# A change to a kernel

A Trainium2 kernel in raw Bass. Each change is traced through the code before it is run; then its result is given, and at the end why.

## The inputs

The reference program's inputs, by name, type and shape:

~~~text
L0_attn_x: float32 [4, 1024, 128]
L0_attn_Wqkv_w: float32 [384, 128]
L0_attn_Wqkv_b: float32 [384]
L0_attn_gn_w: float32 [128]
L0_attn_gn_b: float32 [128]
L0_attn_out_w: float32 [128, 128]
L0_attn_out_b: float32 [128]
L0_ffn_router_w: float32 [16, 128]
L0_ffn_bias: float32 [16]
L0_ffn_gate_w: float32 [16, 128, 128]
L0_ffn_up_w: float32 [16, 128, 128]
L0_ffn_down_w: float32 [16, 128, 128]
L0_ffn_sh_gate_w: float32 [128, 256]
L0_ffn_sh_up_w: float32 [128, 256]
L0_ffn_sh_down_w: float32 [256, 128]
~~~

## The kernel

This version passes the check below. Parts that the changes do not touch are left out, as marked.

~~~python
from contextlib import ExitStack
import concourse.bass as bass
from concourse import mybir
F32 = mybir.dt.float32
F32R = mybir.dt.float32r
ALU = mybir.AluOpType
ACT = mybir.ActivationFunctionType
AX = mybir.AxisListType
P = 128
HEAD = 4
EPS = 1e-5
GROUPS, PER_GROUP = 4, 4
TOP_GROUPS, TOP_K = 2, 4
ROUTED_SCALE = 2.5
SHARED = 2
BLOCK = 512
TILES = BLOCK // P
NEAR_ZERO = 2.0 ** -24
TAKEN = -2.0 ** 126
FIRSTS = (3.0e38, 2.5e38, 2.0e38, 1.5e38)
def macaron_kernel(nc, x, Wqkv_w, Wqkv_b, gn_w, gn_b, out_w, out_b, router_w, bias,
                   gate_w, up_w, down_w, sh_gate_w, sh_up_w, sh_down_w, out):
    BATCH, SEQ, D = x.shape
    E = router_w.shape[0]
    UNITS = SHARED + E
    PAIR = 2 * UNITS
    BT = SEQ // P
    NBLK = BATCH * SEQ // BLOCK
    STEPS = 2 * NBLK
    PAIRS = STEPS // 2
    LAST = PAIRS - 1
    ATT0, ATT1 = 2, BATCH + 2
    LAG = 4
    TS = 2
    SLOTS = 4
    ESEM = 4
    CSEM = 2
    AHEAD = 10
    ROUTE_OPS = 20
    CONSTS = 11
    IDENT_AT = 4
    ATT_OPS = 20
    ATT_ACT = 9
    assert D == P and BT * P == SEQ and NBLK == 2 * BATCH and E == GROUPS * PER_GROUP
    x_v = x.rearrange("b (p j) d -> b p j d", j=BT)
    out_v = out.rearrange("b (p h j) d -> b h p j d", h=2, j=TILES)
    ctx = ExitStack()
    with ctx:
        def sb(name, shape, dt=F32):
            return ctx.enter_context(nc.sbuf_tensor(name, shape, dt))
        def pb(name):
            return ctx.enter_context(nc.psum_tensor(name, [P, 512], F32))
        def sem(name):
            return ctx.enter_context(nc.semaphore(name))
        X = sb("X", [P, BATCH * BT, P])
# ... lines 56 to 58 left out
        XT = sb("XT", [P, BLOCK])
        XT_hi = sb("XT_hi", [P, 2, BLOCK], F32R)
        XT_lo = sb("XT_lo", [P, 2, BLOCK], F32R)
        S = sb("S", [P, 2, BLOCK])
        T = sb("T", [P, TS, BLOCK])
        A = sb("A", [P, SLOTS, BLOCK])
        A_hi = sb("A_hi", [P, SLOTS, BLOCK], F32R)
        A_lo = sb("A_lo", [P, SLOTS, BLOCK], F32R)
        CB = sb("CB", [P, E, BLOCK])
        YT = sb("YT", [P, BLOCK])
# ... lines 69 to 74 left out
        XN = sb("XN", [P, TILES, P])
# ... lines 76 to 96 left out
        CT = sb("CT", [E * TILES, P])
        ones = sb("ones", [P, P])
# ... lines 99 to 101 left out
        before = sb("before", [P, TILES, GROUPS, GROUPS])
# ... lines 103 to 105 left out
        RT = sb("RT", [P, E])
# ... lines 107 to 117 left out
        gw = sb("gw", [P, 1])
        gb = sb("gb", [P, 1])
# ... lines 120 to 125 left out
        XA = sb("XA", [P, BT, P + 1])
        XAT = sb("XAT", [P, BT, P])
        GS = sb("GS", [P, P + 1])
# ... lines 129 to 136 left out
        AT = sb("AT", [P, P + 1])
        Am = sb("Am", [P, P])
        quad = sb("quad", [P, P])
        chvar = sb("chvar", [P, 1])
        chmean = sb("chmean", [P, 1])
        dev = sb("dev", [P, 1])
        dev2 = sb("dev2", [P, 1])
        gvar = sb("gvar", [P, 1])
        gmean = sb("gmean", [P, 1])
        grstd = sb("grstd", [P, 1])
        gsc1 = sb("gsc1", [P, 1])
        gms = sb("gms", [P, 1])
        gsh = sb("gsh", [P, 1])
        z1 = sb("z1", [P, 1])
        zb = sb("zb", [P, P])
        ATs = sb("ATs", [P, P])
        Bm = P1
        brow = Mf
        gateP = [pb("gateP0"), pb("gateP1")]
        upP = [pb("upP0"), pb("upP1")]
        yP = pb("yP")
        prepP = pb("prepP")
        backP = pb("backP")
        attP = pb("attP")
        combT = nc.dram_tensor("combT", [STEPS, E, BLOCK], F32, kind="Internal").ap()
# ... lines 162 to 172 left out
        y_copied, y_back, x_updated = sem("y_copied"), sem("y_back"), sem("x_updated")
        stats_seq, rstd_ready, xn_ready = sem("stats_seq"), sem("rstd_ready"), sem("xn_ready")
        xt_done, xt_hi_ready, xt_lo_ready = sem("xt_done"), sem("xt_hi_ready"), sem("xt_lo_ready")
        xt_ready = sem("xt_ready")
        logits_done, silu_route, route_seq = sem("logits_done"), sem("silu_route"), sem("route_seq")
        norm_seq = sem("norm_seq")
        z_ready, row_added = sem("z_ready"), sem("row_added")
        ct_done, ct_ready, ct_stored = sem("ct_done"), sem("ct_ready"), sem("ct_stored")
        cb_in = [sem(f"cb_in{i}") for i in range(E // CSEM)]
        stored = sem("stored")
        att_seq = sem("att_seq")
        att_pow = sem("att_pow")
        att_pe = sem("att_pe")
        att_act = sem("att_act")
        xa_ready = sem("xa_ready")
        attended = sem("attended")
        block = ctx.enter_context(nc.Block())
        def gate_left(step, w):
            if w < SHARED:
                return silu_done, UNITS * step + w + 1
            return gate_weighted, E * step + w - SHARED + 1
        @block.sync
        def _(sp):
            sp.dma_start(X[:, 0:TILES, :], x_v[0][:, 0:TILES, :]).then_inc(x_first, 16)
            sp.dma_start(R_in[:, :], router_w).then_inc(router_in, 16)
            sp.dma_start(ebias[:, :], bias.unsqueeze(0).broadcast_to([P, E])).then_inc(ebias_in, 16)
            for i, w in enumerate((sh_gate_w, sh_up_w)):
                sp.dma_start(W_in[:, 0:SHARED, i, :],
# ... lines 201 to 203 left out
            for g in range(E // ESEM):
# ... lines 205 to 208 left out
                if g == 0:
                    sp.dma_start(X[:, TILES:BT, :], x_v[0][:, TILES:BT, :]).then_inc(x_second, 16)
            for b in range(1, BATCH):
                sp.dma_start(X[:, b * BT:(b + 1) * BT, :], x_v[b]).then_inc(x_rest, 16)
            for dst, src in ((Wq[:, 0:P], Wqkv_w[0:P]),
                             (Wq[:, P:P + 1], Wqkv_b[0:P].unsqueeze(1)),
# ... lines 215 to 223 left out
            def spread_weights(t, first):
                sp.wait_ge(ct_ready, t + 1)
                sp.dma_start(combT[bass.ds(t, 1)].rearrange("o e (j p) -> (o e j) p", p=P),
                             CT[:, :]).then_inc(ct_stored, 16)
                sp.wait_ge(ct_stored, 16 * (t + 1))
                for g in range(E // CSEM):
                    if not first:
                        sp.wait_ge(gate_weighted, E * (t - 1) + (g + 1) * CSEM)
                    src = combT[bass.ds(t, 1), g * CSEM:(g + 1) * CSEM, :]
                    sp.dma_start(CB[:, g * CSEM:(g + 1) * CSEM, :],
                                 src.broadcast_to([P, CSEM, BLOCK])).then_inc(cb_in[g], 16)
            def store(t):
                sp.wait_ge(x_updated, t + 1)
                blk = t - NBLK
                dst = out_v[bass.ds(blk // 2, 1), bass.ds(blk % 2, 1)]
                sp.dma_start(dst.rearrange("b h p j d -> (b h p) j d"),
                             X[:, bass.ds(blk * TILES, TILES), :]).then_inc(stored, 16)
# ... lines 241 to 249 left out
        def _(pool):
            def split_low(unit):
                pool.wait_ge(w_hi_done, unit + 1)
                pool.tensor_tensor(W_lo[:, unit, :, :], W_in[:, unit, :, :],
                                   W_hi[:, unit, :, :].bitcast(F32),
                                   ALU.subtract).then_inc(w_lo_done, 1)
            def split_activations(n, slot):
                pool.wait_ge(high_done, n + 1)
                pool.tensor_tensor(A_lo[:, slot, :], A[:, slot, :], A_hi[:, slot, :].bitcast(F32),
                                   ALU.subtract).then_inc(low_done, 1)
            def step_rstd(t):
                pool.wait_ge(stats_seq, 4 * (t + 1))
                pool.tensor_tensor(rstd[:, :], vareps[:, :], half[:, 0:TILES],
                                   ALU.pow).then_inc(rstd_ready, 1)
                pool.wait_ge(rstd_ready, 2 * t + 1)
                pool.tensor_tensor(shift[:, :], nmean[:, :], rstd[:, :], ALU.mult).then_inc(rstd_ready, 1)
            def next_low(t, q):
                pool.wait_ge(xt_hi_ready, t + 1)
                pool.tensor_tensor(XT_lo[:, q, :], XT[:, :], XT_hi[:, q, :].bitcast(F32),
                                   ALU.subtract).then_inc(xt_lo_ready, 1)
            pool.memset(ident[:, :], 0.0).then_inc(const_seq, 1)
            pool.memset(half[:, :], -0.5).then_inc(const_seq, 1)
            pool.memset(ones[:, :], 1.0).then_inc(const_seq, 1)
            pool.wait_ge(const_seq, 3)
            pool.affine_select(out=ident[:, :], in_=ident[:, :], compare_op=ALU.not_equal, fill=1.0,
# ... lines 275 to 292 left out
            def pair(p, first, attention, last):
                n = PAIR * p
                for u in range(PAIR):
                    w, s = u % UNITS, u // UNITS
                    early = first and s == 0
                    if early and u < 3:
                        split_low(2 * SHARED + 2 * u)
                        split_low(2 * SHARED + 2 * u + 1)
                    if early and w == 1:
                        step_rstd(1)
                    if w == 13 and not last:
                        step_rstd(2 * p + s + 2)
                    if w == (7 if early else 2) and not (last and s == 1):
                        next_low(2 * p + s + 1, (s + 1) % 2)
                    if attention and u == 3:
                        pool.wait_ge(att_seq, ATT_OPS * (p - ATT0) + 4)
                        pool.tensor_tensor(arstd[:, :], avar[:, :], half[:, :],
                                           ALU.pow).then_inc(att_pow, 1)
                        pool.wait_ge(att_pow, 3 * (p - ATT0) + 1)
                        pool.tensor_tensor(ashift[:, :], anmean[:, :], arstd[:, :],
                                           ALU.mult).then_inc(att_pow, 1)
                    if attention and u == 27:
                        pool.wait_ge(att_seq, ATT_OPS * (p - ATT0) + 15)
                        pool.tensor_tensor(grstd[:, :], gvar[:, :], half[:, 0:1],
                                           ALU.pow).then_inc(att_pow, 1)
                    if attention and u == 34:
                        pool.wait_ge(att_seq, ATT_OPS * (p - ATT0) + 20)
                    if not (first and u == 0):
                        split_activations(n + u - 1, (u - 1) % SLOTS)
                    if attention and u == 34:
                        for g in range(BT // TILES):
                            xb = X[:, bass.ds((p - ATT0) * BT + g * TILES, TILES), :]
                            pool.tensor_tensor(xb, xb, brow[:, :].unsqueeze(1).broadcast_to([P, TILES, P]),
                                               ALU.add).then_inc(row_added, 1)
            for unit in range(2 * SHARED):
                split_low(unit)
            pool.wait_ge(route_seq, ROUTE_OPS)
            pair(0, True, False, False)
            for p in range(1, ATT0):
                pair(p, False, False, False)
# ... lines 333 to 339 left out
        def _(pe):
            def product(dst, hi_w, lo_w, hi_x, lo_x, start, stop):
                pe.matmul(dst, hi_w, hi_x, start=start, stop=False)
                pe.matmul(dst, lo_w, hi_x, start=False, stop=False)
                return pe.matmul(dst, hi_w, lo_x, start=False, stop=stop)
            def down(n, u, t):
                w = u % UNITS
                if w == 0 and not (isinstance(t, int) and t == 0):
                    pe.wait_ge(y_copied, t)
                pe.wait_ge(low_done, n + u + 1)
                product(yP[:, :], W_hi[:, w, 2, :], W_lo[:, w, 2, :], A_hi[:, u % SLOTS, :],
                        A_lo[:, u % SLOTS, :], w == 0, w == UNITS - 1).then_inc(down_done, 1)
            def transpose_back(t):
                pe.wait_ge(y_copied, t + 1)
                for j in range(TILES):
                    mm = pe.transpose(backP[:, j * P:(j + 1) * P], YT[:, j * P:(j + 1) * P], ident[:, :])
                mm.then_inc(y_back, 1)
            def transpose_next(t):
                pe.wait_ge(xn_ready, 2 * (t + 1))
                if not (isinstance(t, int) and t == 0):
                    pe.wait_ge(ct_ready, t)
                for j in range(TILES):
                    mm = pe.transpose(prepP[:, j * P:(j + 1) * P], XN[:, j, :], ident[:, :])
                mm.then_inc(xt_done, 1)
            def logits(t):
                pe.wait_ge(xt_ready, t + 1)
                for j in range(TILES):
                    mm = pe.matmul(prepP[:, j * E:(j + 1) * E], XT[:, j * P:(j + 1) * P], RT[:, :],
                                   start=True, stop=True)
                mm.then_inc(logits_done, 1)
            def transpose_weights(t):
                pe.wait_ge(route_seq, ROUTE_OPS * (t + 1))
                pe.transpose(prepP[:, 0:P], comb[:, :], ident[:, :]).then_inc(ct_done, 1)
            def attention_stage(u, b):
                v = ATT_OPS * b
                if u == 9:
                    pe.wait_ge(xa_ready, b + 1)
                    for j in range(BT):
                        mm = pe.matmul(attP[:, 0:P + 1], XA[:, j, 0:P], XA[:, j, :],
                                       start=(j == 0), stop=(j == BT - 1))
                    mm.then_inc(att_pe, 1)
                if u in (9, 12):
                    g = (u - 9) // 3
                    if g == 0:
                        pe.wait_ge(x_updated, 2 * (b + ATT0))
                    else:
                        pe.wait_ge(att_act, ATT_ACT * b + 2)
                    for j in range(TILES):
                        mm = pe.transpose(backP[:, j * P:(j + 1) * P], XA[:, g * TILES + j, 0:P], ident[:, :])
                    mm.then_inc(att_pe, 1)
                if u == 13:
                    pe.wait_ge(att_act, ATT_ACT * b + 4)
                    pe.matmul(attP[:, 0:P], GS[:, 0:P], WvT[:, :], start=True, stop=True)
                    pe.matmul(attP[:, P:2 * P], s_row[:, :], WvT[:, :], start=True, stop=True)
                    pe.matmul(attP[:, 2 * P:3 * P], s_row[:, :], ident[:, :],
                              start=True, stop=True).then_inc(att_pe, 1)
                if u == 16:
                    pe.wait_ge(att_seq, v + 8)
                    pe.matmul(attP[:, 0:P], WkT[:, :], P1[:, :], start=True, stop=True).then_inc(att_pe, 1)
                if u == 18:
                    pe.wait_ge(att_seq, v + 10)
                    pe.matmul(attP[:, 0:P + 1], Mm[:, :], Wq[:, :], start=True, stop=True)
                    pe.matmul(attP[:, 2 * P:3 * P], Wq[:, 0:P], Mm[:, :],
                              start=True, stop=True).then_inc(att_pe, 1)
                if u == 20:
                    pe.wait_ge(att_act, ATT_ACT * b + 7)
                    pe.matmul(attP[:, 0:P + 1], Am[:, :], Gc[:, :], start=True, stop=True).then_inc(att_pe, 1)
                if u == 23:
                    pe.wait_ge(att_seq, v + 12)
                    pe.matmul(attP[:, 2 * P:2 * P + 1], blkm[:, :], chmean[:, :],
                              start=True, stop=True).then_inc(att_pe, 1)
                if u == 26:
                    pe.wait_ge(att_seq, v + 14)
                    pe.matmul(attP[:, 3 * P:3 * P + 1], blkm[:, :], dev2[:, :],
                              start=True, stop=True).then_inc(att_pe, 1)
                if u == 31:
                    pe.wait_ge(att_act, ATT_ACT * b + 8)
                    pe.wait_ge(att_seq, v + 19)
                    pe.matmul(attP[:, 0:P], ATs[:, :], WoT[:, :], start=True, stop=True)
                    pe.matmul(attP[:, P:2 * P], zb[:, :], WoT[:, :], start=True, stop=True).then_inc(att_pe, 1)
                if u == 34:
                    pe.wait_ge(att_act, ATT_ACT * b + 9)
                    pe.wait_ge(att_seq, v + 20)
                    pe.wait_ge(x_updated, 2 * (b + ATT0) + 1)
                    for g, bank in enumerate((attP, backP)):
                        for j in range(TILES):
                            mm = pe.matmul(bank[:, j * P:(j + 1) * P], XAT[:, g * TILES + j, :], Bm[:, :],
                                           start=True, stop=True)
                        mm.then_inc(att_pe, 1)
            def pair(p, first, attention, last, after=False):
                n, t0 = PAIR * p, 2 * p
                for u in range(PAIR + (LAG if last else 0)):
                    w, s = u % UNITS, u // UNITS
                    if u < PAIR:
                        if first and u < UNITS:
                            if u < AHEAD:
                                pe.wait_ge(w_lo_done, u + 1)
                            else:
                                pe.wait_ge(w_lo_late, u + 1 - AHEAD)
                        if w == 0:
                            pe.wait_ge(xt_lo_ready, t0 + s + 1)
                        left = gate_left(t0 + (u - 2) // UNITS, (u - 2) % UNITS)
                        for i, (dst, done, left) in enumerate(((gateP[u % 2], gate_done, left),
                                                               (upP[u % 2], up_done, (mul_done, n + u - 1)))):
                            if not (first and u < 2):
                                pe.wait_ge(*left)
                            product(dst[:, :], W_hi[:, w, i, :], W_lo[:, w, i, :], XT_hi[:, s, :],
                                    XT_lo[:, s, :], True, True).then_inc(done, 1)
                    if not (first and u < LAG):
                        down(n, u - LAG, t0 + (u - LAG) // UNITS)
                    if w == 6 and not (first and s == 0):
                        if attention and s == 1:
                            pe.wait_ge(att_act, ATT_ACT * (p - ATT0) + 5)
                        if s == 0 and after:
                            pe.wait_ge(attended, 2 * (p - ATT0 + 1))
                        transpose_back(t0 + s - 1)
                    if first and u == 1:
                        transpose_weights(0)
                    if first and u == 6:
                        pe.wait_ge(small_in, 16 * 10)
                        for i, matrix in enumerate((Wk_in, Wv_in, Wo_in)):
                            mm = pe.transpose(attP[:, i * P:(i + 1) * P], matrix[:, :], ident[:, :])
                        mm.then_inc(setup_psum, 1)
                    early = first and s == 0
                    if early and w == 5:
                        transpose_next(1)
                    if not (last and s >= 1):
                        if w == (7 if early else 1):
                            logits(t0 + s + 1)
                        if w == (16 if early else 11):
                            transpose_weights(t0 + s + 1)
                    if w == 17 and not last:
                        transpose_next(t0 + s + 2)
                    if attention:
                        attention_stage(u, p - ATT0)
# ... lines 475 to 490 left out
        def _(act):
            def split_high(unit):
                if unit == 0:
                    act.wait_ge(w_in[0], 48)
                if unit >= SHARED and (unit - SHARED) % ESEM == 0:
                    act.wait_ge(w_in[1 + (unit - SHARED) // ESEM], 48)
                act.copy(W_hi[:, unit, :, :], W_in[:, unit, :, :]).then_inc(w_hi_done, 1)
            def copy_y(t):
                act.wait_ge(down_done, UNITS * (t + 1))
                act.copy(YT[:, :], yP[:, :]).then_inc(y_copied, 1)
            def normalise(t, blk, part):
                act.wait_ge(rstd_ready, 2 * (t + 1))
                for j in range(part * TILES // 2, (part + 1) * TILES // 2):
                    ins = act.activation(XN[:, j, :], X[:, bass.ds(blk * TILES + j, 1), :]
                                         .rearrange("p o d -> p (o d)"), ACT.Identity,
                                         scale=rstd[:, j:j + 1], bias=shift[:, j:j + 1])
                ins.then_inc(xn_ready, 1)
            def next_full(t):
                act.wait_ge(xt_done, t + 1)
                if not (isinstance(t, int) and t == 0):
                    act.wait_ge(xt_lo_ready, t)
                act.copy(XT[:, :], prepP[:, :]).then_inc(xt_ready, 1)
            def next_high(t, q):
                act.wait_ge(xt_ready, t + 1)
                act.copy(XT_hi[:, q, :], XT[:, :]).then_inc(xt_hi_ready, 1)
            def route_silu(t):
                act.wait_ge(route_seq, ROUTE_OPS * t + 2)
                act.activation(sil[:, :, :], lg[:, :, :], ACT.Silu).then_inc(silu_route, 1)
            def copy_weights(t):
                act.wait_ge(ct_done, t + 1)
                if not (isinstance(t, int) and t == 0):
                    act.wait_ge(ct_stored, 16 * t)
                act.copy(CT[:, :], prepP[0:E * TILES, 0:P]).then_inc(ct_ready, 1)
            def attention_stage(u, b):
                if 4 <= u < 8:
                    if u == 4:
                        act.wait_ge(att_pow, 3 * b + 2)
                    for j in range(2 * (u - 4), 2 * (u - 3)):
                        ins = act.activation(XA[:, j, 0:P], X[:, bass.ds(b * BT + j, 1), :]
                                             .rearrange("p o d -> p (o d)"), ACT.Identity,
                                             scale=arstd[:, j:j + 1], bias=ashift[:, j:j + 1])
                    if u == 7:
                        ins.then_inc(xa_ready, 1)
                if u == 10:
                    act.wait_ge(att_pe, 12 * b + 1)
                    act.copy(GS[:, :], attP[:, 0:P + 1]).then_inc(att_act, 1)
                if u == 11:
                    act.wait_ge(att_act, ATT_ACT * b + 1)
                    act.activation(s_row[:, :], ones[:, :], ACT.Identity,
                                   scale=GS[:, P:P + 1]).then_inc(att_act, 1)
                    act.activation(Gn[:, :], attP[:, 0:P], ACT.Identity,
                                   scale=1.0 / SEQ).then_inc(att_act, 1)
                if u in (10, 13):
                    g = (u - 10) // 3
                    act.wait_ge(att_pe, 12 * b + 2 + g)
                    act.copy(XAT[:, g * TILES:(g + 1) * TILES, :], backP[:, :]).then_inc(att_act, 1)
                if u == 19:
                    act.wait_ge(att_pe, 12 * b + 6)
                    act.copy(AT[:, :], attP[:, 0:P + 1]).then_inc(att_act, 1)
                    act.copy(Am[:, :], attP[:, 2 * P:3 * P]).then_inc(att_act, 1)
                if u == 29:
                    act.wait_ge(att_act, ATT_ACT * b + 7)
                    act.wait_ge(att_seq, ATT_OPS * b + 16)
                    act.activation(ATs[:, :], AT[:, 0:P], ACT.Identity,
                                   scale=gsc1[:, :]).then_inc(att_act, 1)
                if u == 32:
                    act.wait_ge(att_pe, 12 * b + 10)
                    act.copy(Bm[:, :], attP[:, 0:P]).then_inc(att_act, 1)
            def pair(p, first, attention, last):
                n, t0 = PAIR * p, 2 * p
                for u in range(PAIR + (LAG + 1 if last else 0)):
                    w, s = u % UNITS, u // UNITS
                    if w == LAG and not (first and s == 0):
                        copy_y(t0 + s - 1)
                    if u < PAIR:
                        act.wait_ge(gate_done, n + u + 1)
                        if w < SHARED:
                            if not (first and u < 2):
                                act.wait_ge(mul_done, n + u - 1)
                            dst = S[:, u % 2, :]
                        else:
                            dst = gateP[u % 2][:, :]
                        act.activation(dst, gateP[u % 2][:, :], ACT.Silu).then_inc(silu_done, 1)
                    if first and u == 1:
                        copy_weights(0)
                    if first and u == 7:
                        act.wait_ge(setup_psum, 2)
                        for i, matrix in enumerate((WkT, WvT, WoT)):
                            act.copy(matrix[:, :], attP[:, i * P:(i + 1) * P]).then_inc(setup_sb, 1)
                    if first and u + AHEAD < UNITS:
                        split_high(u + AHEAD)
                    if u <= PAIR and not (first and u == 0):
                        v = u - 1
                        act.wait_ge(mul_done, n + v + 1)
                        if not (first and v < SLOTS):
                            act.wait_ge(down_done, n + v + 1 - SLOTS)
                        act.copy(A_hi[:, v % SLOTS, :], A[:, v % SLOTS, :]).then_inc(high_done, 1)
                    early = first and s == 0
                    if early and w in (2, 3):
                        normalise(1, 1, w - 2)
                    if not (last and s >= 1):
                        if w == (6 if early else 0):
                            next_full(t0 + s + 1)
                        if w == (6 if early else 1):
                            next_high(t0 + s + 1, (s + 1) % 2)
                        if w == (9 if early else 3):
                            route_silu(t0 + s + 1)
                        if w == (17 if early else 12):
                            copy_weights(t0 + s + 1)
                    if w in (14, 16) and not last:
                        normalise(t0 + s + 2, 2 * ((p + 1) % BATCH) + s, w // 2 - 7)
                    if attention:
                        attention_stage(u, p - ATT0)
            act.wait_ge(const_seq, 2)
            act.activation(warm[:, :], half[:, 0:1], ACT.Silu)
            normalise(0, 0, 0)
            normalise(0, 0, 1)
# ... lines 608 to 625 left out
        def _(dve):
            def merge_stats(seq, base, halves, nmean_out, var_out, tmp):
                dve.wait_ge(seq, base + 1)
                dve.tensor_tensor(tmp[:, 0, :], halves[:, :, 1], halves[:, :, 4], ALU.add)
                dve.tensor_tensor(tmp[:, 1, :], halves[:, :, 1], halves[:, :, 4], ALU.subtract)
                dve.tensor_tensor(tmp[:, 2, :], halves[:, :, 2], halves[:, :, 5], ALU.add).then_inc(seq, 1)
                dve.wait_ge(seq, base + 2)
                dve.tensor_scalar(nmean_out, tmp[:, 0, :], -0.5, None, ALU.mult)
                dve.scalar_tensor_tensor(tmp[:, 3, :], tmp[:, 1, :], 0.25, tmp[:, 1, :], ALU.mult, ALU.mult)
                dve.tensor_scalar(tmp[:, 4, :], tmp[:, 2, :], 1.0 / P, EPS, ALU.mult,
                                  ALU.add).then_inc(seq, 1)
                dve.wait_ge(seq, base + 3)
                dve.tensor_tensor(var_out, tmp[:, 3, :], tmp[:, 4, :], ALU.add).then_inc(seq, 1)
            def split_low(unit):
                dve.wait_ge(w_hi_done, unit + 1)
                dve.tensor_tensor(W_lo[:, unit, :, :], W_in[:, unit, :, :],
                                  W_hi[:, unit, :, :].bitcast(F32), ALU.subtract).then_inc(w_lo_late, 1)
            def stats(t, blk):
                for j in range(TILES):
                    ins = dve.bn_stats(bst[:, j, :], X[:, bass.ds(blk * TILES + j, 1), :]
                                       .rearrange("p o d -> p (o d)"))
                ins.then_inc(stats_seq, 1)
                merge_stats(stats_seq, 4 * t, bst, nmean[:, :], vareps[:, :], parts)
            G16 = TILES * GROUPS
            comb_v = comb[:, 0:E * TILES].rearrange("p (e j) -> p j e", j=TILES)
            def route(t, part):
                base = ROUTE_OPS * t
                sel4 = sel[:, :, :].rearrange("p t (g i) -> p (t g) i", i=PER_GROUP)
                if part == 0:
# ... lines 655 to 660 left out
                    dve.scalar_tensor_tensor(lg[:, :, :].rearrange("p t e -> p (t e)"), near_f, NEAR_ZERO,
                                             flat, ALU.mult, ALU.add).then_inc(route_seq, 1)
                    dve.wait_ge(route_seq, base + 2)
                    dve.reciprocal(rcl[:, :, :], lg[:, :, :]).then_inc(route_seq, 1)
                if part == 1:
                    dve.wait_ge(silu_route, t + 1)
                    dve.wait_ge(route_seq, base + 3)
                    dve.tensor_tensor(score[:, :, :], sil[:, :, :], rcl[:, :, :],
                                      ALU.mult).then_inc(route_seq, 1)
                    dve.wait_ge(route_seq, base + 4)
                    dve.tensor_tensor(sel[:, :, :], score[:, :, :],
                                      ebias[:, :].unsqueeze(1).broadcast_to([P, TILES, E]), ALU.add).then_inc(route_seq, 1)
                if part == 2:
                    dve.wait_ge(route_seq, base + 5)
                    dve.tensor_tensor(hi2[:, :, :], sel4[:, :, 0:2], sel4[:, :, 2:4],
                                      ALU.max).then_inc(route_seq, 1)
                    dve.tensor_tensor(pairs3[:, :, 0:2], sel4[:, :, 0:2], sel4[:, :, 2:4],
                                      ALU.add).then_inc(route_seq, 1)
                    dve.wait_ge(route_seq, base + 6)
                    dve.tensor_tensor(pairs3[:, :, 2], hi2[:, :, 0], hi2[:, :, 1],
                                      ALU.add).then_inc(route_seq, 1)
                    dve.wait_ge(route_seq, base + 8)
                    dve.tensor_reduce(gsc[:, :, :].rearrange("p t g -> p (t g)"), pairs3[:, :, :],
# ... lines 684 to 732 left out
            def residual(t, blk):
                dve.wait_ge(y_back, t + 1)
                xb = X[:, bass.ds(blk * TILES, TILES), :].rearrange("p j d -> p (j d)")
                dve.scalar_tensor_tensor(xb, backP[:, :], 0.5, xb, ALU.mult,
                                         ALU.add).then_inc(x_updated, 1)
            def attention_stage(u, b):
                v = ATT_OPS * b
                if u < 3:
                    if u == 0:
                        dve.wait_ge(x_updated, 2 * b + 2)
                    for j in range(3 * u, min(3 * u + 3, BT)):
                        ins = dve.bn_stats(ast[:, j, :], X[:, bass.ds(b * BT + j, 1), :]
# ... lines 745 to 748 left out
                if u == 11:
                    dve.wait_ge(att_act, ATT_ACT * b + 1)
                    dve.tensor_scalar(Gc[:, P:P + 1], GS[:, P:P + 1], 1.0 / SEQ, None,
                                      ALU.mult).then_inc(att_seq, 1)
                    dve.tensor_scalar(nmu[:, :], GS[:, P:P + 1], -1.0 / SEQ / SEQ, None,
                                      ALU.mult).then_inc(att_seq, 1)
                if u == 14:
                    dve.wait_ge(att_pe, 12 * b + 4)
                    dve.wait_ge(att_seq, v + 6)
                    dve.scalar_tensor_tensor(P1[:, :], bvb[:, :], GS[:, P:P + 1], attP[:, 0:P],
                                             ALU.mult, ALU.add)
                    dve.scalar_tensor_tensor(rv[:, :], bvb[:, :], float(SEQ), attP[:, P:2 * P],
                                             ALU.mult, ALU.add).then_inc(att_seq, 1)
                    dve.scalar_tensor_tensor(Gc[:, 0:P], attP[:, 2 * P:3 * P], nmu[:, :], Gn[:, :],
                                             ALU.mult, ALU.add).then_inc(att_seq, 1)
                if u == 17:
                    dve.wait_ge(att_pe, 12 * b + 5)
                    dve.scalar_tensor_tensor(Mf[:, :], rv[:, :], bk[:, :], attP[:, 0:P],
                                             ALU.mult, ALU.add).then_inc(att_seq, 1)
                    dve.wait_ge(att_seq, v + 9)
                    dve.tensor_tensor(Mm[:, :], Mf[:, :], blk1[:, :], ALU.mult).then_inc(att_seq, 1)
                if u == 21:
                    dve.wait_ge(att_pe, 12 * b + 7)
                    dve.wait_ge(att_act, ATT_ACT * b + 7)
                    dve.tensor_tensor(quad[:, :], attP[:, 0:P], AT[:, 0:P], ALU.mult).then_inc(att_seq, 1)
                    dve.tensor_tensor(chmean[:, :], attP[:, P:P + 1], AT[:, P:P + 1],
                                      ALU.add).then_inc(att_seq, 1)
                if u == 24:
                    dve.wait_ge(att_seq, v + 12)
                    dve.tensor_reduce(chvar[:, :], quad[:, :], AX.X, ALU.add)
                    dve.wait_ge(att_pe, 12 * b + 8)
                    dve.tensor_copy(gmean[:, :], attP[:, 2 * P:2 * P + 1])
                    dve.tensor_tensor(dev[:, :], chmean[:, :], attP[:, 2 * P:2 * P + 1],
                                      ALU.subtract).then_inc(att_seq, 1)
                    dve.wait_ge(att_seq, v + 13)
                    dve.scalar_tensor_tensor(dev2[:, :], dev[:, :], dev[:, :], chvar[:, :],
                                             ALU.mult, ALU.add).then_inc(att_seq, 1)
                if u == 27:
                    dve.wait_ge(att_pe, 12 * b + 9)
                    dve.tensor_scalar(gvar[:, :], attP[:, 3 * P:3 * P + 1], EPS, None,
                                      ALU.add).then_inc(att_seq, 1)
                if u == 29:
                    dve.wait_ge(att_pow, 3 * b + 3)
                    dve.tensor_tensor(gsc1[:, :], grstd[:, :], gw[:, :], ALU.mult).then_inc(att_seq, 1)
                    dve.wait_ge(att_seq, v + 16)
                    dve.tensor_tensor(gms[:, :], gmean[:, :], gsc1[:, :], ALU.mult).then_inc(att_seq, 1)
                    dve.wait_ge(att_seq, v + 17)
                    dve.tensor_tensor(gsh[:, :], gb[:, :], gms[:, :], ALU.subtract).then_inc(att_seq, 1)
                    dve.wait_ge(att_seq, v + 18)
                    dve.scalar_tensor_tensor(z1[:, :], AT[:, P:P + 1], gsc1[:, :], gsh[:, :],
                                             ALU.mult, ALU.add).then_inc(z_ready, 1)
                    dve.wait_ge(z_ready, b + 1)
                    dve.tensor_scalar(zb[:, :], ones[:, :], z1[:, :], None, ALU.mult).then_inc(att_seq, 1)
                if u == 33:
                    dve.wait_ge(att_pe, 12 * b + 10)
                    dve.wait_ge(att_act, ATT_ACT * b + 9)
                    dve.tensor_tensor(brow[:, :], attP[:, P:2 * P], bob[:, :], ALU.add).then_inc(att_seq, 1)
                if u == 35:
                    for g, bank in enumerate((attP, backP)):
                        xb = X[:, bass.ds(b * BT + g * TILES, TILES), :].rearrange("p j d -> p (j d)")
                        dve.wait_ge(att_pe, 12 * b + 11 + g)
                        dve.wait_ge(row_added, 2 * b + 1 + g)
                        dve.tensor_tensor(xb, bank[:, :], xb, ALU.add).then_inc(attended, 1)
            def weight(t, u, w):
                e = w - SHARED
                if e % CSEM == 0:
                    dve.wait_ge(cb_in[e // CSEM], 16 * (t + 1))
                dve.tensor_tensor(T[:, u % TS, :], gateP[u % 2][:, :], CB[:, e, :],
                                  ALU.mult).then_inc(gate_weighted, 1)
            def pair(p, first, attention, last):
                n, t0 = PAIR * p, 2 * p
                for u in range(PAIR):
                    w, s = u % UNITS, u // UNITS
                    early = first and s == 0
                    if w in ((13, 14) if early else (7, 8)) and not (last and s == 1):
                        dve.wait_ge(route_seq, ROUTE_OPS * (t0 + s + 1) + (16 if w in (7, 13) else 17))
                    dve.wait_ge(silu_done, n + u + 1)
                    if w < SHARED:
                        gated = S[:, u % 2, :]
                    else:
                        weight(t0 + s, u, w)
                        gated = T[:, u % TS, :]
                        dve.wait_ge(gate_weighted, E * (t0 + s) + w - SHARED + 1)
                    dve.wait_ge(up_done, n + u + 1)
                    if not (first and u < SLOTS):
                        dve.wait_ge(low_done, n + u + 1 - SLOTS)
                    dve.tensor_tensor(A[:, u % SLOTS, :], upP[u % 2][:, :], gated,
                                      ALU.mult).then_inc(mul_done, 1)
                    if w == 7 and not (first and s == 0):
                        residual(t0 + s - 1, 2 * ((p - 1 + s) % BATCH) + (1 - s))
                    if early and w == 0:
                        dve.wait_ge(x_second, 16)
                        stats(1, 1)
                    if not (last and s == 1):
                        at = 6 if early else 0
                        if at + 2 <= w < at + 10:
                            route(t0 + s + 1, w - at - 2)
                    if w == 12 and not last:
                        if early:
                            dve.wait_ge(x_rest, 16 * (BATCH - 1))
                        dve.wait_ge(mul_done, n + u + 1)
                        stats(t0 + s + 2, 2 * ((p + 1) % BATCH) + s)
                    if first and u + AHEAD < UNITS:
                        split_low(u + AHEAD)
                    if first and u == PAIR - 1:
                        dve.tensor_scalar(blkm[:, :], blk1[:, :], 1.0 / HEAD, None,
                                          ALU.mult).then_inc(attended, 2)
                    if attention:
                        attention_stage(u, p - ATT0)
            dve.memset(comb[:, :], 0.0)
            for i, first_value in enumerate(FIRSTS):
                dve.memset(masked[:, :, i], first_value)
            dve.wait_ge(x_first, 16)
            stats(0, 0)
            dve.wait_ge(xt_hi_ready, 1)
            dve.tensor_tensor(XT_lo[:, 0, :], XT[:, :], XT_hi[:, 0, :].bitcast(F32),
                              ALU.subtract).then_inc(xt_lo_ready, 1)
            dve.wait_ge(ebias_in, 16)
            dve.wait_ge(const_seq, CONSTS)
            for part in range(8):
                if part in (5, 6):
                    dve.wait_ge(route_seq, 16 if part == 5 else 17)
                route(0, part)
            pair(0, True, False, False)
# ... lines 873 to 880 left out
_INS = ["L0_attn_x", "L0_attn_Wqkv_w", "L0_attn_Wqkv_b", "L0_attn_gn_w", "L0_attn_gn_b",
        "L0_attn_out_w", "L0_attn_out_b", "L0_ffn_router_w", "L0_ffn_bias", "L0_ffn_gate_w",
        "L0_ffn_up_w", "L0_ffn_down_w", "L0_ffn_sh_gate_w", "L0_ffn_sh_up_w", "L0_ffn_sh_down_w"]
_OUTS = [((4, 1024, 128), "float32")]
def kernel(**inputs):
# ... lines 886 to 891 left out
    for name in _INS:
        a = _np.ascontiguousarray(inputs[name])
        arrays[f"in_{name}_dram"] = a
        args.append(nc.dram_tensor(f"in_{name}_dram", a.shape, _mybir.dt.from_np(a.dtype), kind="ExternalInput").ap())
    for i, (shape, dtype) in enumerate(_OUTS):
        dt = _mybir.dt.from_np(_np.dtype(dtype))
        args.append(nc.dram_tensor(f"out_{i}_dram", shape, dt, kind="ExternalOutput").ap())
# ... lines 899 to 903 left out
~~~

## The check

Each version is built for the chip and then run in the instruction-level simulator with its race detector on. The run must end, and the outputs must be finite and agree with the reference within bounds. A version can fail by a data race, a semaphore race, a deadlock, NaN or inf, wrong values, a read of memory that it has not written, or a refusal by the build. The simulator fills memory that was never written with NaN and refuses most reads of bytes that still belong to an earlier tile.

## Change 1, to the kernel above

~~~diff
--- before.py
+++ after.py
@@ -39,8 +39,8 @@
     ROUTE_OPS = 20
     CONSTS = 11
     IDENT_AT = 4
-    ATT_OPS = 20
-    ATT_ACT = 9
+    ATT_OPS = 16
+    ATT_ACT = 11
     assert D == P and BT * P == SEQ and NBLK == 2 * BATCH and E == GROUPS * PER_GROUP
     x_v = x.rearrange("b (p j) d -> b p j d", j=BT)
     out_v = out.rearrange("b (p h j) d -> b h p j d", h=2, j=TILES)
@@ -142,12 +142,9 @@
         dev = sb("dev", [P, 1])
         dev2 = sb("dev2", [P, 1])
         gvar = sb("gvar", [P, 1])
-        gmean = sb("gmean", [P, 1])
+        dmean = sb("dmean", [P, 1])
         grstd = sb("grstd", [P, 1])
         gsc1 = sb("gsc1", [P, 1])
-        gms = sb("gms", [P, 1])
-        gsh = sb("gsh", [P, 1])
-        z1 = sb("z1", [P, 1])
         zb = sb("zb", [P, P])
         ATs = sb("ATs", [P, P])
         Bm = P1
@@ -176,7 +173,7 @@
         xt_ready = sem("xt_ready")
         logits_done, silu_route, route_seq = sem("logits_done"), sem("silu_route"), sem("route_seq")
         norm_seq = sem("norm_seq")
-        z_ready, row_added = sem("z_ready"), sem("row_added")
+        row_added = sem("row_added")
         ct_done, ct_ready, ct_stored = sem("ct_done"), sem("ct_ready"), sem("ct_stored")
         cb_in = [sem(f"cb_in{i}") for i in range(E // CSEM)]
         stored = sem("stored")
@@ -300,30 +297,30 @@
                         split_low(2 * SHARED + 2 * u + 1)
                     if early and w == 1:
                         step_rstd(1)
-                    if w == 13 and not last:
+                    if w == 14 and not last:
                         step_rstd(2 * p + s + 2)
                     if w == (7 if early else 2) and not (last and s == 1):
                         next_low(2 * p + s + 1, (s + 1) % 2)
-                    if attention and u == 3:
+                    if attention and u == 4:
                         pool.wait_ge(att_seq, ATT_OPS * (p - ATT0) + 4)
                         pool.tensor_tensor(arstd[:, :], avar[:, :], half[:, :],
                                            ALU.pow).then_inc(att_pow, 1)
                         pool.wait_ge(att_pow, 3 * (p - ATT0) + 1)
                         pool.tensor_tensor(ashift[:, :], anmean[:, :], arstd[:, :],
                                            ALU.mult).then_inc(att_pow, 1)
-                    if attention and u == 27:
+                    if attention and u == 28:
                         pool.wait_ge(att_seq, ATT_OPS * (p - ATT0) + 15)
                         pool.tensor_tensor(grstd[:, :], gvar[:, :], half[:, 0:1],
                                            ALU.pow).then_inc(att_pow, 1)
-                    if attention and u == 34:
-                        pool.wait_ge(att_seq, ATT_OPS * (p - ATT0) + 20)
                     if not (first and u == 0):
                         split_activations(n + u - 1, (u - 1) % SLOTS)
-                    if attention and u == 34:
-                        for g in range(BT // TILES):
-                            xb = X[:, bass.ds((p - ATT0) * BT + g * TILES, TILES), :]
-                            pool.tensor_tensor(xb, xb, brow[:, :].unsqueeze(1).broadcast_to([P, TILES, P]),
-                                               ALU.add).then_inc(row_added, 1)
+                    if attention and u in (33, 34):
+                        g = u - 33
+                        if g == 0:
+                            pool.wait_ge(att_seq, ATT_OPS * (p - ATT0 + 1))
+                        xb = X[:, bass.ds((p - ATT0) * BT + g * TILES, TILES), :]
+                        pool.tensor_tensor(xb, xb, brow[:, :].unsqueeze(1).broadcast_to([P, TILES, P]),
+                                           ALU.add).then_inc(row_added, 1)
             for unit in range(2 * SHARED):
                 split_low(unit)
             pool.wait_ge(route_seq, ROUTE_OPS)
@@ -412,20 +409,21 @@
                     pe.wait_ge(att_seq, v + 14)
                     pe.matmul(attP[:, 3 * P:3 * P + 1], blkm[:, :], dev2[:, :],
                               start=True, stop=True).then_inc(att_pe, 1)
-                if u == 31:
-                    pe.wait_ge(att_act, ATT_ACT * b + 8)
-                    pe.wait_ge(att_seq, v + 19)
+                if u == 30:
+                    pe.wait_ge(att_act, ATT_ACT * b + 10)
                     pe.matmul(attP[:, 0:P], ATs[:, :], WoT[:, :], start=True, stop=True)
                     pe.matmul(attP[:, P:2 * P], zb[:, :], WoT[:, :], start=True, stop=True).then_inc(att_pe, 1)
-                if u == 34:
-                    pe.wait_ge(att_act, ATT_ACT * b + 9)
-                    pe.wait_ge(att_seq, v + 20)
-                    pe.wait_ge(x_updated, 2 * (b + ATT0) + 1)
-                    for g, bank in enumerate((attP, backP)):
-                        for j in range(TILES):
-                            mm = pe.matmul(bank[:, j * P:(j + 1) * P], XAT[:, g * TILES + j, :], Bm[:, :],
-                                           start=True, stop=True)
-                        mm.then_inc(att_pe, 1)
+                if u in (33, 34):
+                    g, bank = u - 33, (attP, backP)[u - 33]
+                    if g == 0:
+                        pe.wait_ge(att_act, ATT_ACT * b + 11)
+                        pe.wait_ge(att_seq, v + 16)
+                    else:
+                        pe.wait_ge(x_updated, 2 * (b + ATT0) + 1)
+                    for j in range(TILES):
+                        mm = pe.matmul(bank[:, j * P:(j + 1) * P], XAT[:, g * TILES + j, :], Bm[:, :],
+                                       start=True, stop=True)
+                    mm.then_inc(att_pe, 1)
             def pair(p, first, attention, last, after=False):
                 n, t0 = PAIR * p, 2 * p
                 for u in range(PAIR + (LAG if last else 0)):
@@ -522,14 +520,14 @@
                     act.wait_ge(ct_stored, 16 * t)
                 act.copy(CT[:, :], prepP[0:E * TILES, 0:P]).then_inc(ct_ready, 1)
             def attention_stage(u, b):
-                if 4 <= u < 8:
-                    if u == 4:
+                if 5 <= u < 9:
+                    if u == 5:
                         act.wait_ge(att_pow, 3 * b + 2)
-                    for j in range(2 * (u - 4), 2 * (u - 3)):
+                    for j in range(2 * (u - 5), 2 * (u - 4)):
                         ins = act.activation(XA[:, j, 0:P], X[:, bass.ds(b * BT + j, 1), :]
                                              .rearrange("p o d -> p (o d)"), ACT.Identity,
                                              scale=arstd[:, j:j + 1], bias=ashift[:, j:j + 1])
-                    if u == 7:
+                    if u == 8:
                         ins.then_inc(xa_ready, 1)
                 if u == 10:
                     act.wait_ge(att_pe, 12 * b + 1)
@@ -549,11 +547,14 @@
                     act.copy(AT[:, :], attP[:, 0:P + 1]).then_inc(att_act, 1)
                     act.copy(Am[:, :], attP[:, 2 * P:3 * P]).then_inc(att_act, 1)
                 if u == 29:
-                    act.wait_ge(att_act, ATT_ACT * b + 7)
-                    act.wait_ge(att_seq, ATT_OPS * b + 16)
+                    act.wait_ge(att_pow, 3 * b + 3)
+                    act.activation(gsc1[:, :], grstd[:, :], ACT.Identity, scale=gw[:, :]).then_inc(att_act, 1)
+                    act.wait_ge(att_act, ATT_ACT * b + 8)
                     act.activation(ATs[:, :], AT[:, 0:P], ACT.Identity,
                                    scale=gsc1[:, :]).then_inc(att_act, 1)
-                if u == 32:
+                    act.activation(zb[:, :], dmean[:, :].broadcast_to([P, P]), ACT.Identity,
+                                   scale=gsc1[:, :], bias=gb[:, :]).then_inc(att_act, 1)
+                if u == 31:
                     act.wait_ge(att_pe, 12 * b + 10)
                     act.copy(Bm[:, :], attP[:, 0:P]).then_inc(att_act, 1)
             def pair(p, first, attention, last):
@@ -597,8 +598,8 @@
                             route_silu(t0 + s + 1)
                         if w == (17 if early else 12):
                             copy_weights(t0 + s + 1)
-                    if w in (14, 16) and not last:
-                        normalise(t0 + s + 2, 2 * ((p + 1) % BATCH) + s, w // 2 - 7)
+                    if w in (15, 16) and not last:
+                        normalise(t0 + s + 2, 2 * ((p + 1) % BATCH) + s, w - 15)
                     if attention:
                         attention_stage(u, p - ATT0)
             act.wait_ge(const_seq, 2)
@@ -640,11 +641,12 @@
                 dve.wait_ge(w_hi_done, unit + 1)
                 dve.tensor_tensor(W_lo[:, unit, :, :], W_in[:, unit, :, :],
                                   W_hi[:, unit, :, :].bitcast(F32), ALU.subtract).then_inc(w_lo_late, 1)
-            def stats(t, blk):
+            def rows(t, blk):
                 for j in range(TILES):
                     ins = dve.bn_stats(bst[:, j, :], X[:, bass.ds(blk * TILES + j, 1), :]
                                        .rearrange("p o d -> p (o d)"))
                 ins.then_inc(stats_seq, 1)
+            def stats(t):
                 merge_stats(stats_seq, 4 * t, bst, nmean[:, :], vareps[:, :], parts)
             G16 = TILES * GROUPS
             comb_v = comb[:, 0:E * TILES].rearrange("p (e j) -> p j e", j=TILES)
@@ -777,7 +779,7 @@
                     dve.wait_ge(att_seq, v + 12)
                     dve.tensor_reduce(chvar[:, :], quad[:, :], AX.X, ALU.add)
                     dve.wait_ge(att_pe, 12 * b + 8)
-                    dve.tensor_copy(gmean[:, :], attP[:, 2 * P:2 * P + 1])
+                    dve.tensor_tensor(dmean[:, :], AT[:, P:P + 1], attP[:, 2 * P:2 * P + 1], ALU.subtract)
                     dve.tensor_tensor(dev[:, :], chmean[:, :], attP[:, 2 * P:2 * P + 1],
                                       ALU.subtract).then_inc(att_seq, 1)
                     dve.wait_ge(att_seq, v + 13)
@@ -787,28 +789,15 @@
                     dve.wait_ge(att_pe, 12 * b + 9)
                     dve.tensor_scalar(gvar[:, :], attP[:, 3 * P:3 * P + 1], EPS, None,
                                       ALU.add).then_inc(att_seq, 1)
-                if u == 29:
-                    dve.wait_ge(att_pow, 3 * b + 3)
-                    dve.tensor_tensor(gsc1[:, :], grstd[:, :], gw[:, :], ALU.mult).then_inc(att_seq, 1)
-                    dve.wait_ge(att_seq, v + 16)
-                    dve.tensor_tensor(gms[:, :], gmean[:, :], gsc1[:, :], ALU.mult).then_inc(att_seq, 1)
-                    dve.wait_ge(att_seq, v + 17)
-                    dve.tensor_tensor(gsh[:, :], gb[:, :], gms[:, :], ALU.subtract).then_inc(att_seq, 1)
-                    dve.wait_ge(att_seq, v + 18)
-                    dve.scalar_tensor_tensor(z1[:, :], AT[:, P:P + 1], gsc1[:, :], gsh[:, :],
-                                             ALU.mult, ALU.add).then_inc(z_ready, 1)
-                    dve.wait_ge(z_ready, b + 1)
-                    dve.tensor_scalar(zb[:, :], ones[:, :], z1[:, :], None, ALU.mult).then_inc(att_seq, 1)
-                if u == 33:
-                    dve.wait_ge(att_pe, 12 * b + 10)
-                    dve.wait_ge(att_act, ATT_ACT * b + 9)
+                if u == 32:
+                    dve.wait_ge(att_act, ATT_ACT * b + 11)
                     dve.tensor_tensor(brow[:, :], attP[:, P:2 * P], bob[:, :], ALU.add).then_inc(att_seq, 1)
-                if u == 35:
-                    for g, bank in enumerate((attP, backP)):
-                        xb = X[:, bass.ds(b * BT + g * TILES, TILES), :].rearrange("p j d -> p (j d)")
-                        dve.wait_ge(att_pe, 12 * b + 11 + g)
-                        dve.wait_ge(row_added, 2 * b + 1 + g)
-                        dve.tensor_tensor(xb, bank[:, :], xb, ALU.add).then_inc(attended, 1)
+                if u in (34, 35):
+                    g, bank = u - 34, (attP, backP)[u - 34]
+                    xb = X[:, bass.ds(b * BT + g * TILES, TILES), :].rearrange("p j d -> p (j d)")
+                    dve.wait_ge(att_pe, 12 * b + 11 + g)
+                    dve.wait_ge(row_added, 2 * b + 1 + g)
+                    dve.tensor_tensor(xb, bank[:, :], xb, ALU.add).then_inc(attended, 1)
             def weight(t, u, w):
                 e = w - SHARED
                 if e % CSEM == 0:
@@ -838,7 +827,8 @@
                         residual(t0 + s - 1, 2 * ((p - 1 + s) % BATCH) + (1 - s))
                     if early and w == 0:
                         dve.wait_ge(x_second, 16)
-                        stats(1, 1)
+                        rows(1, 1)
+                        stats(1)
                     if not (last and s == 1):
                         at = 6 if early else 0
                         if at + 2 <= w < at + 10:
@@ -847,7 +837,9 @@
                         if early:
                             dve.wait_ge(x_rest, 16 * (BATCH - 1))
                         dve.wait_ge(mul_done, n + u + 1)
-                        stats(t0 + s + 2, 2 * ((p + 1) % BATCH) + s)
+                        rows(t0 + s + 2, 2 * ((p + 1) % BATCH) + s)
+                    if w == 13 and not last:
+                        stats(t0 + s + 2)
                     if first and u + AHEAD < UNITS:
                         split_low(u + AHEAD)
                     if first and u == PAIR - 1:
@@ -859,7 +851,8 @@
             for i, first_value in enumerate(FIRSTS):
                 dve.memset(masked[:, :, i], first_value)
             dve.wait_ge(x_first, 16)
-            stats(0, 0)
+            rows(0, 0)
+            stats(0)
             dve.wait_ge(xt_hi_ready, 1)
             dve.tensor_tensor(XT_lo[:, 0, :], XT[:, :], XT_hi[:, 0, :].bitcast(F32),
                               ALU.subtract).then_inc(xt_lo_ready, 1)
~~~

### Trace

1. The diff, hunk by hunk.
- Constants: ATT_OPS 20→16, ATT_ACT 9→11.
- Buffers: `dmean` replaces `gmean`; `gms`, `gsh`, `z1` go. Semaphore `z_ready` goes.
- Pool: `step_rstd` to w 14, `arstd`/`ashift` to u 4, `grstd` to u 28; the `brow` adds split over u 33 and 34.
- PE: ATs/zb matmuls (attP) to u 30 on one wait; the last matmuls split, attP at u 33, backP at u 34.
- ACT: XA to u 5–8; `gsc1`, `ATs`, `zb` at u 29; `Bm` at u 31; `normalise` at w 15, 16.
- DVE: `stats` split into `rows` (w 12) and `stats` (w 13); `dmean` at u 24; the u 29 chain removed; `brow` at u 32; final adds at u 34 and 35.

2. Does att_seq total 16? `merge_stats` accounts for the first four: the printed helper adds three, and the row statistics add one in the partly omitted part, which Pool's unchanged wait for 4 matches. Then u 11 gives 5, 6; u 14 gives 7, 8; u 17 gives 9, 10; u 21 gives 11, 12; u 24 gives 13, 14; u 27 gives 15; `brow` at u 32 gives 16. Batch 1 starts at v=16 and batch 3 ends at 64. PE's `v + 16` and Pool's `ATT_OPS * (p - ATT0 + 1)` name the same value.

3. Does att_act total 11? GS 1, first XAT 2, s_row 3, Gn 4, second XAT 5, AT 6, Am 7, gsc1 8, ATs 9, zb 10, Bm 11. Apart from ACT's own old wait for 7 at u 29, users of 1 to 7 are unchanged. PE waits for 10 at u 30 and 11 at u 33; DVE waits for 11 at u 32. att_pe still has 12: 10 at u 30, 11 at u 33, 12 at u 34, matching `12 * b + 11 + g`. These counts agree.

4. The removed DVE block carried waits on att_pow 3b+3 and att_seq 16 to 18, and z_ready. ACT now takes `act.wait_ge(att_pow, 3 * b + 3)` before reading grstd, then `ATT_ACT * b + 8` before ATs and zb read gsc1. Its old wait for att_act 7, covering AT, is included in 8. The new zb is dmean·gsc1 + gb, which equals AT·gsc1 + gb − gmean·gsc1, the old z1 spread over P columns. Values hold up to rounding.

5. Who writes dmean before ACT reads it? `dve.tensor_tensor(dmean[:, :], AT[:, P:P + 1], attP[:, 2 * P:2 * P + 1], ALU.subtract)` has no increment. Later DVE instructions raise att_seq to 15, Pool's grstd waits for 15, and ACT waits for that pow. The Trainium skill describes VectorE's queue as strict FIFO, and increments fire on completion, so 15 stands behind dmean. AT was covered by DVE's wait for att_act 7 at u 21, and the attP column by att_pe 8. Only one input is PSUM, as the Trainium skill requires of a VectorE instruction.

6. gw and gb change reader, from DVE to ACT. Has ACT any wait for their DMA? At first-pair u 7 it waits `setup_psum, 2`. PE's u 6 increment follows `pe.wait_ge(small_in, 16 * 10)`. The loads of gw and gb themselves are in omitted lines. Visible names needing small loads are Wq twice, Wk_in, Wv_in, Wo_in, bk, bvb, bob, gw and gb: ten, which fits 160 if they share that semaphore. On that count ACT stands behind all ten by pair 0, and u 29 of pair 2 is far later.

7. Operand legality on ACT: scale and bias as [P,1] SBUF pointers are a described form of ACTIVATE. The input is `dmean[:, :].broadcast_to([P, P])`, a [P,1] read with a free step of 0; partitions still come from dim 0. The Trainium skill does not say anything against a repeated read on ScalarE. `broadcast_to` on SBUF patterns already occurs for ebias and brow, though on a middle dimension. This is the least covered spot for the build, but no printed line refuses it.

8. attP at u 30: PE dropped the att_seq 19 wait. Could DVE's gvar read of attP still be running? att_act 10 follows att_pow 3, which follows att_seq 15, the increment on gvar itself. ACT's AT and Am copies are 6 and 7, below 10. The bank is free.

9. attP at u 31 and 32: Bm is copied from columns 0:P by ACT, brow reads P:2P by DVE, same bank and quadrants. DVE waits for att_act 11, so the reads are serial; the dropped att_pe 10 wait sits inside it, since ACT waited for that before Bm. At u 33 PE writes attP after both 11 and 16. Mf (brow) was last read by DVE itself, in the instruction that raises att_seq to 10, and DVE's wait for att_seq 12 at u 24 covers that read; P1 (Bm) was last read by PE before att_pe 5.

10. At u 34 PE writes backP while DVE may read attP: different banks. backP's previous reader is the residual at u 25, raising x_updated to 2p+1, exactly `2 * (b + ATT0) + 1`. Next pair, `transpose_back` at u 6 waits attended 2·(p−ATT0+1) where `after` is set; for p=3 this is 4, being 2 from blkm plus one each from u 34 and 35. attP's next writer at u 9 waits xa_ready, behind the next att_seq values and so behind DVE's adds.

11. X between Pool and DVE: group 0 is added at u 33 by Pool (row_added 2b+1), group 1 at u 34 (2b+2). DVE waits `2 * b + 1 + g` for each half. Pool is behind att_seq 16, hence behind ACT's XA reads. For p=2, b=0 touches blocks 0, 1; residuals touch 3 and 4; normalise in that pair reads batch 3. No overlap.

12. Cycles? Each engine's slot order is checked. Pool u 28 waits DVE u 27, which waits PE u 26, which waits DVE u 24. ACT u 29 waits Pool u 28. PE u 30 waits ACT u 29, whose high copy needs mul(28) and down_done through unit 24, issued by PE at u 28. ACT u 31 waits PE u 30; DVE u 32 waits ACT u 31; Pool u 33 and PE u 33 wait DVE u 32; DVE u 34 waits both. mul(34) needs low(30), issued by Pool at u 31. mul(32) needs low(28), Pool u 29. All edges point backwards.

13. The early moves: Pool u 4 waits for 4, produced on DVE in its first slots (exact unit omitted, previously early enough for Pool u 3). ACT u 5 needs Pool u 4, placed before split(3). PE u 9 waits xa_ready from ACT u 8, whose gate(8) precedes it. No cycle.

14. rows and stats split. t=2: rows at w 12 raises stats_seq to 9, stats at w 13 to 12; Pool w 14 waits 4·3=12; ACT w 15 waits rstd_ready 6; PE w 17 waits xn_ready 6. Last: t=15 at p=6, u 31, 64. Nothing printed writes bst between; attention uses ast. The old vareps and nmean reads by Pool precede low_done values that DVE has since waited for. `normalise` parts are w−15 = 0, 1. For t=0 and 1 both calls remain together.

15. Weighing: no fault followed from any place. The riskiest new access is zb's ACT read of gb and dmean, closed by `act.wait_ge(att_pow, 3 * b + 3)` for dmean and `act.wait_ge(setup_psum, 2)` for gb, with the omitted DMA lines as residual doubt. The forecast is that this version passes.

Verdict before the run: it passes the check (chance of passing: 88 in 100).

### Result

The version passed the check. It also gave the right result on a Trainium2 chip.

## Why change 1 passed

A near version failed with a data race:

~~~text
PsumBankConflict: PSUM bank conflict (core 0): DVE READ(attP) and the earlier Activation READ(attP) both use PSUM bank 7, partitions 0-31, and nothing orders them: the earlier instruction is Activation instruction #310 and engine DVE is only synchronized with Activation instructions through #308.
Prior Instruction I-4469 : ACT TensorCopy wait:S[att_pe]>=R[Activation_tmp_4466] out=[dt.float32@P1_set:[[128, 128], [1, 128]]] in=[dt.float32@attP_set:[[512, 128], [1, 128]]]  update:S[att_act]++1
[cut]
~~~

From that version to this one:

~~~diff
--- before.py
+++ after.py
@@ -790,6 +790,6 @@
                     dve.tensor_scalar(gvar[:, :], attP[:, 3 * P:3 * P + 1], EPS, None,
                                       ALU.add).then_inc(att_seq, 1)
-                if u == 31:
-                    dve.wait_ge(att_pe, 12 * b + 10)
+                if u == 32:
+                    dve.wait_ge(att_act, ATT_ACT * b + 11)
                     dve.tensor_tensor(brow[:, :], attP[:, P:2 * P], bob[:, :], ALU.add).then_inc(att_seq, 1)
                 if u in (34, 35):
~~~

The tightest place is bank attP just after the `ATs`/`zb` matmuls. ACT reads columns 0:P with `act.copy(Bm[:, :], attP[:, 0:P]).then_inc(att_act, 1)` and DVE reads P:2P of the same bank for `brow`. The columns are disjoint, but the Trainium skill's PSUM page says two engines on one bank and quadrant collide, reads against reads included.

In this version DVE first executes `dve.wait_ge(att_act, ATT_ACT * b + 11)`. Increment 11 of each batch is the `Bm` copy's own, so the copy has completed. The dropped PE wait is implied, because ACT took `act.wait_ge(att_pe, 12 * b + 10)` before that copy.

The near version had `dve.wait_ge(att_pe, 12 * b + 10)` at u 31 instead. That is the same PE event that releases ACT, so both readers start from it with nothing between them. Its message names this: a DVE read of attP against Activation instruction #310, an ACT TensorCopy from attP into P1 (the buffer `Bm` aliases) that updates att_act, with DVE synchronized only through #308. The message does not print the DVE instruction, but the only changed lines make it the `brow` add. The kernel before the change held the same order with `ATT_ACT * b + 9`.

The trace in hindsight. The forecast was right, and step 9 decided it: it names the ACT and DVE reads of one bank and closes them with att_act 11, exactly what the near version lacked. Step 15 ranked zb's read of gb and dmean as riskiest instead; the near run points to `brow`.

The recounts hold: att_seq 16, att_act 11, att_pe 12, stats_seq 9 to 12.

Step 10's "backP's previous reader is the residual at u 25, raising x_updated to 2p+1" holds: residuals through t0 give 2p+1.

Step 2's first four increments, step 6's ten small loads and step 13's early DVE slots rested on left-out lines; step 7's operand rested on an open builder question. The pass settles them for the checker, and the chip run gave the right result.

To carry over. When a wait is swapped while two engines read one PSUM bank and quadrant after the same matmul, check that one reader is ordered after the other, as here by waiting for the other's own increment: waiting only for the matmul leaves the reads unordered, even on disjoint columns.
